# A change to a kernel

A Trainium2 kernel in raw Bass. Each change is traced through the code before it is run; then its result is given, and at the end why.

## The inputs

From the reference program:

~~~python
kernel_name = 'mk_recurrent_d1_jaxref_r4_a3bbb2'
~~~

The reference program's inputs, by name, type and shape:

~~~text
L0_attn_hidden_states: float32 [4, 1024, 512]
L0_attn_Wq: float32 [512, 2048]
L0_attn_Wk: float32 [512, 2048]
L0_attn_Wv: float32 [512, 2048]
L0_attn_Wb: float32 [512, 16]
L0_attn_bb: float32 [16]
L0_attn_Wg: float32 [512, 2048]
L0_attn_Wo: float32 [2048, 512]
L0_attn_qconv_w: float32 [2048, 4]
L0_attn_qconv_b: float32 [2048]
L0_attn_kconv_w: float32 [2048, 4]
L0_attn_kconv_b: float32 [2048]
L0_attn_qn_w: float32 [128]
L0_attn_qn_b: float32 [128]
L0_attn_kn_w: float32 [128]
L0_attn_kn_b: float32 [128]
L0_ffn_w_r: float32 [512]
L0_ffn_b_r: float32 []
L0_ffn_w1: float32 [512, 2048]
L0_ffn_b1: float32 [2048]
L0_ffn_w2: float32 [2048, 512]
L0_ffn_b2: float32 [512]
~~~

## The kernel

This version passes the check below. Parts that the changes do not touch are left out, as marked.

~~~python
from contextlib import ExitStack
import numpy as np
import concourse.bass as bass
from concourse import mybir
ALU = mybir.AluOpType
ACT = mybir.ActivationFunctionType
F32 = mybir.dt.float32
F32R = mybir.dt.float32r
I32 = mybir.dt.int32
P = 128
EPS = 1e-5
BANK = 512
class Shapes:
    def __init__(self, x, wq, wb, qn_w, w1):
        self.B, self.L, self.D = x.shape
# ... lines 16 to 19 left out
        self.KC = self.D // P
        self.NC = self.L // P
        self.HALVES = self.L // BANK
        self.SEL = self.L // 2
        self.ST = self.SEL // P
        self.N = self.B * self.H
        self.BLK = self.F // P
# ... lines 27 to 29 left out
def after(eng, sem, n):
    if isinstance(n, int) and n <= 0:
        return
    eng.wait_ge(sem, n)
# ... lines 34 to 40 left out
def row(ap, n):
    return ap[n] if isinstance(n, int) else ap[bass.ds(n, 1)].squeeze(0)
def stage_tokens(nc, s, a, scratch, keep):
    B, L, D, H, KC, NC = s.B, s.L, s.D, s.H, s.KC, s.NC
    ROUTER = 32
    with ExitStack() as ctx:
        def sb(name, shape, dt=F32):
            return ctx.enter_context(nc.sbuf_tensor("tk_" + name, shape, dt))
        def two(name, shape, dt=F32):
            return [sb(f"{name}{i}", shape, dt) for i in range(2)]
        def sem(name):
            return ctx.enter_context(nc.semaphore("tk_" + name))
# ... lines 53 to 78 left out
        S = {n: sem(n) for n in names.split()}
        x_loaded = [[sem(f"x_loaded{i}_{half}") for half in range(2)] for i in range(2)]
        w_recurrence, w_loaded = keep["w_raw"], keep["w_loaded"]
        x_rows = a["x"].rearrange("b (c p) d -> b p c d", p=P)
# ... lines 83 to 87 left out
        def _(sp):
            def load_x(par, b):
                for half in range(2):
                    chunks = slice(half * NC // 2, (half + 1) * NC // 2)
                    sp.dma_start(x_in[par][:, chunks], x_rows[b][:, chunks]).then_inc(x_loaded[par][half], 16)
            with nc.allow_non_contiguous_dma("small constants"):
                load_x(0, B - 1)
                sp.dma_start(w_raw[:, :, 0:H], a["wb"].rearrange("(k p) h -> p k h", p=P)).then_inc(S["consts_loaded"], 16)
                sp.dma_start(w_raw[:, :, ROUTER:ROUTER + 1], a["w_r"].rearrange("(k p o) -> p k o", p=P, o=1)
                             ).then_inc(S["consts_loaded"], 16)
                sp.dma_start(bias[0:H], a["bb"].rearrange("(h o) -> h o", o=1)).then_inc(S["consts_loaded"], 16)
                sp.dma_start(bias[ROUTER:ROUTER + 1], a["b_r"].rearrange("(h o) -> h o", o=1)
                             ).then_inc(S["consts_loaded"], 16)
                load_x(1, B - 2)
            for n, b, par in sequences:
# ... lines 103 to 105 left out
                elif b == 1:
                    for i in range(2):
                        for j, name in enumerate(("wq", "wk", "wv")):
                            sp.dma_start(w_recurrence[i][:, j], a[name].rearrange("(k p) n -> p k n", p=P)[:, :, i * P:(i + 1) * P]
                                         ).then_inc(w_loaded[i], 16)
# ... lines 111 to 121 left out
            for stored in ("score_stored", "decay_stored", "cum_stored"):
                sp.wait_ge(S[stored], 16 * B)
            for stored in ("hi_stored", "lo_stored"):
                sp.wait_ge(S[stored], 16 * (B - 1))
        @block.gpsimd
        def _(pool):
            nc.gpsimd.memset(minus_half[:], -0.5).then_inc(S["consts_set"], 1)
            nc.gpsimd.memset(w_hi[:].bitcast(F32), 0.0).then_inc(S["consts_set"], 1)
            nc.gpsimd.memset(w_lo[:].bitcast(F32), 0.0).then_inc(S["consts_set"], 1)
            nc.gpsimd.memset(keep["ident"][:], 0.0).then_inc(S["consts_set"], 1)
            nc.gpsimd.memset(inside[:], 1.0).then_inc(S["consts_set"], 1)
            pool.wait_ge(S["consts_set"], 5)
            nc.gpsimd.affine_select(out=keep["ident"][:], in_=keep["ident"][:], compare_op=ALU.not_equal,
                                    fill=1.0, base=0, pattern=[[-1, P]], channel_multiplier=1
                                    ).then_inc(S["consts_set"], 1)
            nc.gpsimd.memset(inside[:].rearrange("h (c t) -> h c t", t=P)[:, :, 0:1], 0.0).then_inc(S["consts_set"], 1)
# ... lines 138 to 140 left out
            pool.wait_ge(w_loaded[0], 16 * 3)
# ... lines 142 to 146 left out
        def _(act):
            act.wait_ge(S["consts_loaded"], 64)
            act.wait_ge(S["consts_set"], 3)
# ... lines 150 to 152 left out
            def normalise(n, par):
                act.wait_ge(S["shift_done"], n + 1)
                act.wait_ge(S["rstd_done"], n + 1)
                after(act, S["t_done"], KC * n)
                for c in range(NC):
                    last = nc.scalar.activation(xn[:, c], x_in[par][:, c], ACT.Identity,
                                                bias=shift[par][:, c:c + 1], scale=rstd[par][:, c:c + 1])
                last.then_inc(S["xn_done"], 1)
# ... lines 161 to 176 left out
        def _(dve):
# ... lines 178 to 207 left out
            dve.wait_ge(S["consts_set"], 7)
            for n, b, par in sequences:
# ... lines 210 to 222 left out
                nc.vector.tensor_tensor(decay[:], one_minus[:], inside[:], ALU.mult).then_inc(S["decay_done"], 1)
# ... lines 224 to 230 left out
                nc.vector.tensor_copy(keep["beta_steps"][:, :, b * H:(b + 1) * H], ps_tok[:]).then_inc(S["tok_done"], 1)
        @block.tensor
        def _(pe):
            pe.wait_ge(S["consts_set"], 6)
            for n, b, par in sequences:
# ... lines 236 to 247 left out
                for half in range(s.HALVES):
                    cols = slice(half * BANK, (half + 1) * BANK)
                    for k in range(KC):
                        nc.tensor.matmul(ps_gate[:, cols], w_hi[:, k], xt_hi[:, k, cols], start=k == 0, stop=False)
                        nc.tensor.matmul(ps_gate[:, cols], w_hi[:, k], xt_lo[:, k, cols], start=False, stop=False)
                        last = nc.tensor.matmul(ps_gate[:, cols], w_lo[:, k], xt_hi[:, k, cols],
                                                start=False, stop=k == KC - 1)
                last.then_inc(S["gate_mm"], 1)
                pe.wait_ge(S["beta_done"], n + 1)
                after(pe, S["tok_done"], n)
# ... lines 258 to 263 stand in the diff
        self.nc, self.s, self.keep = nc, s, keep
        self.x = a["x"].rearrange("b l d -> (b l) d")
        self.ids = sb("ids", [P, s.B, s.ST], I32)
        self.x_rows = sb("x_rows", [P, s.ST, s.D])
# ... lines 268 to 273 left out
        names = "ids_loaded minus_half_set x_loaded x_kept stats_done mean_done var_done rstd_done shift_done xn_done"
        self.S = {n: ctx.enter_context(nc.semaphore("kept_" + n)) for n in names.split()}
    def load_ids(self, sp, scratch):
        s = self.s
        rows = scratch["ids"].rearrange("(b h p t) o -> h p b (t o)", p=P, t=s.ST, h=s.L // s.SEL)[0]
        sp.dma_start(self.ids[:], rows).then_inc(self.S["ids_loaded"], 16)
# ... lines 280 to 291 left out
        nc, s, S = self.nc, self.s, self.S
# ... lines 293 to 312 left out
                                     ).then_inc(self.S["rstd_done"], 1)
    def shifts(self, dve, b):
        dve.wait_ge(self.S["rstd_done"], b + 1)
# ... lines 316 to 326 stand in the diff
    B, L, H, KC, NC, N = s.B, s.L, s.H, s.KC, s.NC, s.N
    TAPS = a["qconv_w"].shape[1]
    PAD = TAPS - 1
    LAG_B, LAG_C, LAG_D = 1, 2, 3
    PEELED_PAIRS = 2
    PAIRS = N // 2
    PPS = s.PAIRS_PER_SEQ
    with ExitStack() as ctx:
        def sb(name, shape, dt=F32):
            return ctx.enter_context(nc.sbuf_tensor("rc_" + name, shape, dt))
        def two(name, shape, dt=F32):
            return [sb(f"{name}{i}", shape, dt) for i in range(2)]
        def sem(name):
            return ctx.enter_context(nc.semaphore("rc_" + name))
        ident = keep["ident"]
        xt_hi, xt_lo = keep["xt_hi"], keep["xt_lo"]
# ... lines 343 to 350 stand in the diff
        k_cm = two("k_cm", [P, L])
        k_state = two("k_state", [P, NC, P])
        v_beta = two("v_beta", [P, NC, P])
        decay_all = two("decay_all", [P, L])
        cum_all = two("cum_all", [P, L])
        dmat = two("dmat", [P, NC, P])
# ... lines 357 to 359 left out
        o_sb = two("o_sb", [P, NC, P])
# ... lines 361 to 374 left out
        ps_proj = ctx.enter_context(nc.psum_tensor("rc_ps_proj", [P, 2, L], F32))
        ps_work = ctx.enter_context(nc.psum_tensor("rc_ps_work", [P, 2, L], F32))
        names = """consts_loaded consts_set v_half
            q_projected k_projected v_projected q_raw k_raw q_tap k_tap q_conv k_conv q_silu k_silu v_copied
            q_turned k_turned q_tok k_tok stats_q stats_k small_done rstd_done shift_done q_normed k_normed
# ... lines 380 to 382 left out
        S = {n: sem(n) for n in names.split()}
        S["w_split"], w_loaded = keep["w_split"], keep["w_loaded"]
        xt_loaded = [sem(f"xt_loaded{i}") for i in range(2)]
# ... lines 386 to 392 stand in the diff
        o_rows = scratch["o"].rearrange("(c p) n -> p c n", p=P)
        W_PARTS, CONV_PARTS = 3, 4
        class At:
            def __init__(self, u, par, lag=0):
# ... lines 397 to 399 left out
                self.live = not isinstance(self.i, int) or 0 <= self.i < N
        def after_step(eng, name, i, per=1, part=None):
            if isinstance(i, int):
# ... lines 403 to 405 left out
            eng.wait_ge(S[name], per * i + (per if part is None else part))
        def after_pair(eng, semaphore, pair, per=16):
            if isinstance(pair, int) and pair < 0:
                return
            eng.wait_ge(semaphore, per * pair + per)
# ... lines 411 to 423 left out
        def _(sp):
            def load_weights(pair, head):
                for par in range(2):
                    after(sp, S["w_split"], 2 * (2 * pair + par - 1))
                    for j in range(W_PARTS):
                        sp.dma_start(w_raw[par][:, j], w_views[j][:, :, bass.ds((head + par) * P, P)]
                                     ).then_inc(w_loaded[par], 16)
# ... lines 431 to 443 left out
            with nc.allow_non_contiguous_dma("per-channel constants"):
                for half in range(s.HALVES):
                    sp.sem_inc(xt_loaded[half], 32)
                for j in range(2):
                    for n, name in enumerate((("qn_w", "qn_b"), ("kn_w", "kn_b"))[j]):
                        sp.dma_start(norm[:, j, n:n + 1], a[name].rearrange("(n o) -> n o", o=1)
                                     ).then_inc(S["consts_loaded"], 16)
                sp.dma_start(score_tok[:], scratch["score"].rearrange("b (c p) -> p (b c)", p=P)
                             ).then_inc(S["consts_loaded"], 16)
                load_constants(0, 0, 0)
                with sp.Fori(0, B - 1) as b:
# ... lines 455 to 458 left out
                    for half in range(s.HALVES):
                        cols = slice(half * BANK, (half + 1) * BANK)
                        sp.wait_ge(S[("v_half", "v_projected")[half]], b * H + H)
                        for part, name in ((xt_hi, "xt_hi"), (xt_lo, "xt_lo")):
                            sp.dma_start(part[:, :, cols].bitcast(F32), row(scratch[name], b + 1)[:, :, cols]
                                         ).then_inc(xt_loaded[half], 16)
                    load_constants((b + 1) * PPS, 0, b + 1)
# ... lines 466 to 471 stand in the diff
        def _(pool):
            nc.gpsimd.memset(minus_half[:], -0.5).then_inc(S["consts_set"], 1)
            nc.gpsimd.memset(raw[0][:, 0:PAD], 0.0).then_inc(S["consts_set"], 1)
            nc.gpsimd.memset(raw[1][:, 0:PAD], 0.0).then_inc(S["consts_set"], 1)
            for c in range(NC):
                last = nc.gpsimd.tensor_copy(chunk_ident[:, c], ident[:])
            last.then_inc(S["consts_set"], 1)
            nc.gpsimd.iota(token_row[:], pattern=[[1, L]], base=0, channel_multiplier=0,
                           allow_small_or_imprecise_dtypes=True).then_inc(S["consts_set"], 1)
            nc.gpsimd.iota(token_col[:], pattern=[[0, B], [P, NC]], base=0, channel_multiplier=1,
                           allow_small_or_imprecise_dtypes=True).then_inc(S["consts_set"], 1)
            nc.gpsimd.iota(first_slot[:], pattern=[[L, B], [0, NC]], base=0, channel_multiplier=0,
                           allow_small_or_imprecise_dtypes=True).then_inc(S["consts_set"], 1)
# ... lines 485 to 492 left out
            def step(u, par):
                B_, D_, nxt = At(u, par, LAG_B), At(u, par, LAG_D), At(u, par, -1)
# ... lines 495 to 528 left out
            pool.wait_ge(S["scattered"], 16 * PAIRS)
        @block.scalar
        def _(act):
            act.wait_ge(S["consts_loaded"], 16 * 5)
            act.wait_ge(S["consts_set"], 7)
# ... lines 534 to 542 left out
            def step(u, par):
                A_, B_, C_, D_ = (At(u, par, lag) for lag in (0, LAG_B, LAG_C, LAG_D))
                proj_of = lambda pos: ps_proj[:, (par + pos) % 2]
                def ready(j, name_in, name_out, out):
# ... lines 547 to 552 left out
                    nc.scalar.activation(out[:], work(par, j), ACT.Identity,
                                         bias=norm[:, j, 1:2], scale=norm[:, j, 0:1]).then_inc(S[name_out], 1)
                def own_raw(j):
                    n = "qk"[j]
                    after_step(act, n + "_projected", A_.i)
                    after_step(act, n + "_conv", A_.i - 1, PAD)
                    nc.scalar.activation(raw[j][:, PAD:], proj_of(j), ACT.Copy).then_inc(S[n + "_raw"], 1)
                def tap(j):
                    n = "qk"[j]
# ... lines 562 to 568 stand in the diff
                    n = "qk"[j]
                    after_step(act, n + "_turned", B_.i)
                    after_step(act, n + "_back", B_.i - 1)
                    nc.scalar.activation(tok[j][:], work(par, 2 + j), ACT.Copy).then_inc(S[n + "_tok"], 1)
# ... lines 573 to 579 stand in the diff
                    silu(0)
                if A_.live:
                    own_raw(0)
                if C_.live:
                    ready(1, "k_back", "k_ready", k_cm[C_.par])
                if B_.live:
# ... lines 586 to 598 left out
                if A_.live:
                    after_step(act, "v_projected", A_.i)
                    after_step(act, "v_turned", A_.i - 2)
                    nc.scalar.activation(v_cm[par][:], proj_of(2), ACT.Copy).then_inc(S["v_copied"], 1)
                if D_.live:
# ... lines 604 to 607 left out
                    act.dma_start(o_rows[:, :, bass.ds(D_.i * P, P)], o_sb[D_.par][:]).then_inc(o_stored[D_.par], 16)
                if B_.live:
                    after_step(act, "rstd_done", B_.i)
                    after_step(act, "shift_done", B_.i)
                    for c in range(NC):
                        last = nc.scalar.activation(tok[1][:, c], tok[1][:, c], ACT.Identity,
                                                    bias=small[:, 7, 1, c:c + 1], scale=small[:, 6, 1, c:c + 1])
                    last.then_inc(S["k_normed"], 1)
# ... lines 616 to 623 stand in the diff
            dve.wait_ge(S["consts_set"], 7)
            def work(par, pos):
                return ps_work[:, (par + pos) % 2]
            def chunks(ap):
                return ap.rearrange("p (c t) -> p c t", t=P)
            def step(u, par):
                A_, B_, C_, D_ = (At(u, par, lag) for lag in (0, LAG_B, LAG_C, LAG_D))
                def convolve(j):
                    n = "qk"[j]
                    after_step(dve, n + "_raw", B_.i)
                    after_step(dve, n + "_tap", B_.i)
# ... lines 635 to 642 stand in the diff
                    after_step(dve, n + "_tok", B_.i)
                    for c in range(NC):
                        last = nc.vector.bn_stats(stats[:, j, c], tok[j][:, c])
                    last.then_inc(S["stats_" + n], 1)
                def variance():
                    m_even, q_even, m_odd, q_odd = (stats[:, :, :, n] for n in (1, 2, 4, 5))
                    after_step(dve, "stats_q", B_.i)
                    after_step(dve, "stats_k", B_.i)
                    after_step(dve, "q_normed", B_.i - 1)
                    after_step(dve, "k_normed", B_.i - 1)
# ... lines 653 to 664 left out
                def normalise():
                    after_step(dve, "rstd_done", B_.i)
                    nc.vector.scalar_tensor_tensor(out=small[:, 7], in0=small[:, 0], scalar=-0.5, in1=small[:, 6],
                                                   op0=ALU.mult, op1=ALU.mult).then_inc(S["shift_done"], 1)
                    after_step(dve, "shift_done", B_.i)
                    for c in range(NC):
                        last = nc.vector.tensor_scalar(tok[0][:, c], tok[0][:, c], small[:, 6, 0, c:c + 1],
                                                       small[:, 7, 0, c:c + 1], ALU.mult, ALU.add)
                    last.then_inc(S["q_normed"], 1)
# ... lines 674 to 676 left out
                if C_.live:
                    after_pair(dve, decay_loaded[C_.par], C_.pair)
                    after_step(dve, "scores_done", C_.i - 2)
                    nc.vector.tensor_tensor_scan(dmat[C_.par][:].rearrange("p c t -> p (c t)"), decay_all[C_.par][:],
                                                 chunk_ident[:].rearrange("p c t -> p (c t)"), 0.0,
                                                 ALU.mult, ALU.add).then_inc(S["dmat_done"], 1)
# ... lines 683 to 714 left out
                if C_.live:
# ... lines 716 to 718 left out
                    gate = keep["beta_steps"][:, :, bass.ds(C_.i, 1)].to_broadcast([P, NC, P])
# ... lines 720 to 723 left out
            def ranks(u):
# ... lines 725 to 740 left out
                nc.vector.tensor_scalar(token_id[:], token_col[:, bass.ds(u, 1)], 1.0, first_slot[:, bass.ds(u, 1)],
                                        ALU.mult, ALU.add).then_inc(S["id_done"], 1)
# ... lines 743 to 745 left out
        def _(pe):
# ... lines 747 to 752 left out
            def step(u, par):
                A_, B_, C_, D_ = (At(u, par, lag) for lag in (0, LAG_B, LAG_C, LAG_D))
                def project(pos, half):
# ... lines 756 to 763 left out
                    if pos == 0:
                        pe.wait_ge(xt_loaded[half], (A_.i // H) * 32 + 32)
                    out = ps_proj[:, (par + pos) % 2, half * BANK:(half + 1) * BANK]
                    cols = slice(half * BANK, (half + 1) * BANK)
                    for k in range(KC):
                        hi, lo = w_hi[par][:, pos, k], w_lo[par][:, pos, k]
# ... lines 770 to 788 left out
                if B_.live:
                    after_step(pe, "q_silu", B_.i)
                    after_step(pe, "q_ready", C_.i)
                    turn(work(par, 2), lambda c: act_cm[0][:, c * P:(c + 1) * P]).then_inc(S["q_turned"], 1)
                if A_.live:
                    project(1, 0)
                if B_.live:
                    after_step(pe, "k_silu", B_.i)
                    after_step(pe, "k_ready", C_.i)
                    turn(work(par, 3), lambda c: act_cm[1][:, c * P:(c + 1) * P]).then_inc(S["k_turned"], 1)
# ... lines 799 to 833 left out
                if D_.live:
# ... lines 835 to 837 left out
                    for c in range(NC):
                        out = work(par, 8)[:, c * P:(c + 1) * P]
                        last = nc.tensor.matmul(out, scores[:, c], v_beta[D_.par][:, c], start=True, stop=c == 0)
                        if c:
# ... lines 842 to 848 stand in the diff
    tag = "gt_" if gated else "ff_"
    GROUP = 4
    GROUPS = BLK // GROUP
    WIDE = GROUP * P
    with ExitStack() as ctx:
        def sb(name, shape, dt=F32):
            return ctx.enter_context(nc.sbuf_tensor(tag + name, shape, dt))
        def two(name, shape, dt=F32):
            return [sb(f"{name}{i}", shape, dt) for i in range(2)]
        def sem(name):
            return ctx.enter_context(nc.semaphore(tag + name))
        ident = keep["ident"]
        up_hi = sb("up_hi", [P, GROUPS, KC, WIDE], F32R)
# ... lines 862 to 869 stand in the diff
        wide_hi = two("wide_hi", [P, SEL], F32R)
        wide_lo = two("wide_lo", [P, SEL], F32R)
# ... lines 872 to 879 stand in the diff
            result = sb("result", [P, ST, D])
            ids_f = sb("ids_f", [P, B, ST])
            seq_shift = sb("seq_shift", [P, B, ST])
            o_ids_f = sb("o_ids_f", [P, B, ST])
        ps_up = ctx.enter_context(nc.psum_tensor(tag + "ps_up", [P, 2, SEL], F32))
        ps_turn = ctx.enter_context(nc.psum_tensor(tag + "ps_turn", [P, 2, SEL], F32))
        ps_out = ctx.enter_context(nc.psum_tensor(tag + "ps_out", [P, ST, D], F32))
        names = """consts_loaded w_hi_done w_lo_done x_turned x_hi_done x_lo_done
            up_mm wide_done wide_hi_done wide_lo_done down_mm stored"""
# ... lines 889 to 903 stand in the diff
            return isinstance(b, int) and b == B - 1
# ... lines 905 to 940 stand in the diff
                    sp.dma_start(x_rows[:], row(kept_x, b)).then_inc(S["x_loaded"], 16)
                peeled(sp, 1, B, sequence)
            if not gated:
# ... lines 944 to 950 stand in the diff
            def gather(out, source, index):
                return nc.gpsimd.indirect_dma_start(out=out, out_offset=None, in_=source,
                                                    in_offset=bass.IndirectOffsetOnAxis(ap=index, axis=0))
            def gather_o(b, g):
                if b or g > 1:
                    pool.wait_ge(S["o_turned"], BLK * b + GROUP * (g - 1))
                into = o_rows[g % 2] if gated else keep["o_rows"]
                for t in range(ST):
                    gather(into[:, t], scratch["o"].rearrange("l (g w) -> (l g) w", w=WIDE),
                           o_ids[:, g, b, t:t + 1]).then_inc(o_gathered[g % 2], 16)
            def scatter(b):
# ... lines 962 to 964 left out
                for t in range(ST):
                    nc.gpsimd.indirect_dma_start(
                        out=a["out"].rearrange("b l d -> (b l) d"),
# ... lines 968 to 973 stand in the diff
                    gather_o(b, 1)
                    if b:
                        scatter(b - 1)
# ... lines 977 to 979 left out
                pool.wait_ge(S["stored"], 16 * ST * B)
            else:
                nc.gpsimd.iota(seq_shift[:], pattern=[[-(L * B - 1) * GROUPS, B], [0, ST]], base=0,
                               channel_multiplier=0, allow_small_or_imprecise_dtypes=True
                               ).then_inc(S["seq_shift_set"], 1)
# ... lines 985 to 996 stand in the diff
                after(act, S["up_mm"], BLK * b)
                for k in range(KC):
                    act.wait_ge(S["x_turned"], KC * b + k + 1)
                    nc.scalar.activation(xt_hi[:, k], ps_turn[:, k % 2], ACT.Copy).then_inc(S["x_hi_done"], 1)
            def normalise(b):
                act.wait_ge(kept.S["x_loaded"], 16 * (ST * b + ST))
# ... lines 1003 to 1009 stand in the diff
                split_x(b)
                for m in range(BLK):
                    if pieces and m % GROUP == 0 and m // GROUP + 1 < GROUPS:
                        for n in range(4):
# ... lines 1014 to 1021 stand in the diff
                                             bias=b1[:, m:m + 1]).then_inc(S["wide_done"], 1)
                    act.wait_ge(S["wide_done"], BLK * b + m + 1)
                    after(act, S["down_mm"], BLK * b + m - 1)
                    nc.scalar.activation(wide_hi[m % 2][:], wide[m % 2][:], ACT.Copy).then_inc(S["wide_hi_done"], 1)
                    if not gated and m == NORM_M and not is_last(b):
                        normalise(b + 1)
                    if gated and m == SILU_M:
# ... lines 1029 to 1038 stand in the diff
            sequence(B - 1)
# ... lines 1040 to 1046 stand in the diff
                dve.wait_ge(kept.S["ids_loaded"], 16)
                nc.vector.tensor_copy(ids_f[:], ids[:]).then_inc(S["ids_f_done"], 1)
                dve.wait_ge(S["ids_f_done"], 1)
                dve.wait_ge(S["seq_shift_set"], 1)
                nc.vector.scalar_tensor_tensor(out=o_ids_f[:], in0=ids_f[:], scalar=float(B * GROUPS),
                                               in1=seq_shift[:], op0=ALU.mult, op1=ALU.add
                                               ).then_inc(S["o_ids_f_done"], 1)
                dve.wait_ge(S["o_ids_f_done"], 1)
                for g in range(GROUPS):
                    last = nc.vector.tensor_scalar(o_ids[:, g], o_ids_f[:], float(g), None, ALU.add)
                last.then_inc(S["o_ids_done"], 1)
            def finish(b):
                dve.wait_ge(S["down_mm"], BLK * b + BLK)
                if gated:
                    dve.wait_ge(S["silu_done"], b + 1)
                    for t in range(ST):
# ... lines 1063 to 1069 stand in the diff
            def plus(b):
                dve.wait_ge(S["times_done"], ST * b + ST)
                dve.wait_ge(S["x_loaded"], 16 * b + 16)
                nc.vector.tensor_tensor(x_rows[:], x_rows[:], ffn, ALU.add).then_inc(S["plus_done"], 1)
            def sequence(b, pieces=False):
                for k in range(KC):
                    dve.wait_ge(S["x_hi_done"], KC * b + k + 1)
                    nc.vector.tensor_tensor(xt_lo[:, k], ps_turn[:, k % 2], xt_hi[:, k].bitcast(F32), ALU.subtract
# ... lines 1078 to 1080 left out
                for m in range(BLK):
                    if pieces and m % GROUP == 0 and m // GROUP + 1 < GROUPS:
                        for n in range(4):
                            split_piece(4 * (m // GROUP + 1) + n)
                    if gated:
                        dve.wait_ge(S["gate_done"], BLK * b + m + 1)
# ... lines 1087 to 1093 stand in the diff
                    nc.vector.tensor_tensor(wide_lo[m % 2][:], wide[m % 2][:], wide_hi[m % 2][:].bitcast(F32),
                                            ALU.subtract).then_inc(S["wide_lo_done"], 1)
                    if gated and m == PLUS_M and not pieces:
                        plus(b - 1)
                    if not gated and not is_last(b):
                        if m == STAT_M:
# ... lines 1100 to 1115 stand in the diff
        @block.tensor
        def _(pe):
            def turn_x(b, k):
                if gated and k < 2:
                    after(pe, S["wide_done"], BLK * b + k - 1)
                else:
                    after(pe, S["x_lo_done"], KC * b + k - 1)
                for t in range(ST):
                    last = nc.tensor.transpose(ps_turn[:, k % 2, t * P:(t + 1) * P],
                                               xn_rows[:, t, k * P:(k + 1) * P], ident[:])
                last.then_inc(S["x_turned"], 1)
            def up(b, m):
                g, j = divmod(m, GROUP)
                if isinstance(b, int) and b == 0 and j % HALF_G == 0:
                    pe.wait_ge(S["w_lo_done"], 4 * g + j // HALF_G + 1)
                after(pe, S["gate_done" if gated else "wide_done"], BLK * b + m - 1)
                for k in range(KC):
# ... lines 1133 to 1135 left out
                    hi, lo = (w[:, g, k, j * P:(j + 1) * P] for w in (up_hi, up_lo))
# ... lines 1137 to 1141 left out
                if gated:
# ... lines 1143 to 1146 left out
                    else:
                        pe.wait_ge(S["wide_done"], BLK * b + m - 1)
# ... lines 1149 to 1152 left out
            def down(b, m):
                g, j = divmod(m, GROUP)
                if isinstance(b, int) and b == 0 and j % HALF_G == 0:
                    pe.wait_ge(S["w_lo_done"], 4 * g + 2 + j // HALF_G + 1)
                pe.wait_ge(S["wide_hi_done"], BLK * b + m + 1)
                pe.wait_ge(S["wide_lo_done"], BLK * b + m + 1)
                for t in range(ST):
                    if m == 0:
                        after(pe, S["times_done" if gated else "result_done"], ST * (b - 1) + t + 1)
                    cols = slice(t * P, (t + 1) * P)
                    hi, lo = wide_hi[m % 2][:, cols], wide_lo[m % 2][:, cols]
# ... lines 1164 to 1167 left out
            def sequence(b):
                if gated:
                    pe.wait_ge(keep["xn_loaded"], 16 * b + 16)
                else:
                    pe.wait_ge(kept.S["xn_done"], b + 1)
# ... lines 1173 to 1194 left out
def build(nc, a):
    s = Shapes(a["x"], a["wq"], a["wb"], a["qn_w"], a["w1"])
    def dram(name, shape, dt=F32):
        return nc.dram_tensor("scratch_" + name, shape, dt).ap()
    scratch = {
# ... lines 1200 to 1202 left out
        "decay": dram("decay", [s.N, s.L]),
        "cum": dram("cum", [s.N, s.L]),
        "o": dram("o", [s.L, s.B * s.HD]),
        "ids": dram("ids", [s.B * s.L, 1], I32),
        "kept_x": dram("kept_x", [s.B * s.SEL, s.D]),
        "kept_xn": dram("kept_xn", [s.B * s.SEL, s.D]),
        "ffn": dram("ffn", [s.B * s.SEL, s.D]),
    }
# ... lines 1211 to 1237 stand in the diff
        stage_kept_tokens(nc, s, a, scratch, keep, kept, gated=True)
def kernel(**inputs):
    import concourse.bacc as bacc
# ... lines 1241 to 1252 left out
    result = run_bass_kernel_spmd(nc, [arrays], core_ids=[0])
    return result.results[0]["out"]
~~~

## The check

Each version is built for the chip and then run in the instruction-level simulator with its race detector on. The run must end, and the outputs must be finite and agree with the reference within bounds. A version can fail by a data race, a semaphore race, a deadlock, NaN or inf, wrong values, a read of memory that it has not written, or a refusal by the build. The simulator fills memory that was never written with NaN and refuses most reads of bytes that still belong to an earlier tile.

## Change 1, to the kernel above

~~~diff
--- before.py
+++ after.py
@@ -258,6 +258,15 @@
                 for c in range(NC):
                     last = nc.tensor.transpose(ps_tok[:, c], beta[:, c * P:(c + 1) * P], keep["ident"][0:H, 0:H])
                 last.then_inc(S["tok_mm"], 1)
+def weight_piece(s, a, keep, gated, n):
+    up, down = (a["wg"], a["wo"]) if gated else (a["w1"], a["w2"])
+    g, part = divmod(n, 4)
+    first = (4 * g + 2 * (part % 2)) * P
+    place = keep["staging"][:, n % 2]
+    if part < 2:
+        return up.rearrange("(k p) n -> p k n", p=P)[:, :, first:first + 2 * P], place
+    return (down[first:first + 2 * P, :].rearrange("(m p) n -> p m n", p=P),
+            place.rearrange("p k w -> p (k w)").rearrange("p (m d) -> p m d", d=s.D))
 class KeptRows:
     def __init__(self, nc, s, a, ctx, keep):
         sb = lambda name, shape, dt=F32: ctx.enter_context(nc.sbuf_tensor("kept_" + name, shape, dt))
@@ -316,11 +325,11 @@
         self.nc.vector.scalar_tensor_tensor(out=self.shift[:], in0=self.mean_var[:, :, 0], scalar=-1.0,
                                             in1=self.rstd[:], op0=ALU.mult, op1=ALU.mult
                                             ).then_inc(self.S["shift_done"], 1)
-    def normalise(self, act, b, xn_rows):
+    def normalise(self, act, b):
         act.wait_ge(self.S["shift_done"], b + 1)
         act.wait_ge(self.S["rstd_done"], b + 1)
         for t in range(self.s.ST):
-            last = self.nc.scalar.activation(xn_rows[:, t], self.x_rows[:, t], ACT.Identity,
+            last = self.nc.scalar.activation(self.keep["xn_rows"][:, t], self.x_rows[:, t], ACT.Identity,
                                              bias=self.shift[:, t:t + 1], scale=self.rstd[:, t:t + 1])
         last.then_inc(self.S["xn_done"], 1)
 def stage_recurrence(nc, s, a, scratch, keep, kept):
@@ -343,8 +352,8 @@
         w_raw, w_hi, w_lo = keep["w_raw"], keep["w_hi"], keep["w_lo"]
         conv = two("conv", [P, 2, TAPS + 1])
         norm = sb("norm", [P, 2, 2])
-        raw = [sb("raw_q", [P, PAD + L]), sb("raw_k", [P, PAD + L])]
-        act_cm = [sb("act_q", [P, L]), sb("act_k", [P, L])]
+        raw = [keep["raw"][:, j * (PAD + L):(j + 1) * (PAD + L)] for j in range(2)]
+        act_cm = [keep["xn_rows"][:].rearrange("p t d -> p (t d)")[:, j * L:(j + 1) * L] for j in range(2)]
         tok = [sb("tok_q", [P, NC, P]), sb("tok_k", [P, NC, P])]
         v_cm = two("v_cm", [P, L])
         q_cm = two("q_cm", [P, L])
@@ -386,7 +395,7 @@
         conv_loaded = [sem(f"conv_loaded{i}") for i in range(2)]
         decay_loaded = [sem(f"decay_loaded{i}") for i in range(2)]
         cum_loaded = [sem(f"cum_loaded{i}") for i in range(2)]
-        o_stored = [sem(f"o_stored{i}") for i in range(2)]
+        o_stored = keep["o_stored"]
         w_views = [a[n].rearrange("(k p) n -> p k n", p=P) for n in ("wq", "wk", "wv")]
         conv_w = [a["qconv_w"], a["kconv_w"]]
         conv_b = [a["qconv_b"].rearrange("(n o) -> n o", o=1), a["kconv_b"].rearrange("(n o) -> n o", o=1)]
@@ -466,6 +475,11 @@
                 with sp.Fori(0, PPS - 1) as hp:
                     load_weights((B - 1) * PPS + hp + 1, hp * 2 + 2)
                     load_constants((B - 1) * PPS + hp + 1, hp * 2 + 2, B - 1)
+                sp.wait_ge(S["q_conv"], PAD * N)
+                sp.wait_ge(S["k_conv"], PAD * N)
+                for n in range(2):
+                    source, staged = weight_piece(s, a, keep, False, n)
+                    sp.dma_start(staged, source).then_inc(keep["piece_loaded"][False][n], 16)
                 sp.wait_ge(S["scattered"], 16 * PAIRS)
                 kept.load_ids(sp, scratch)
         @block.gpsimd
@@ -562,7 +576,7 @@
                     if j == 0:
                         after_pair(act, conv_loaded[par], A_.pair, 16 * CONV_PARTS)
                     after_step(act, n + "_turned", A_.i - 1)
-                    nc.scalar.activation(act_cm[j][:], proj_of(j), ACT.Identity,
+                    nc.scalar.activation(act_cm[j], proj_of(j), ACT.Identity,
                                          bias=conv[par][:, j, TAPS:TAPS + 1],
                                          scale=conv[par][:, j, PAD:TAPS]).then_inc(S[n + "_tap"], 1)
                 def tokens(j):
@@ -573,7 +587,7 @@
                 def silu(j):
                     n = "qk"[j]
                     after_step(act, n + "_conv", B_.i, PAD)
-                    nc.scalar.activation(act_cm[j][:], act_cm[j][:], ACT.Silu).then_inc(S[n + "_silu"], 1)
+                    nc.scalar.activation(act_cm[j], act_cm[j], ACT.Silu).then_inc(S[n + "_silu"], 1)
                 if C_.live:
                     ready(0, "q_back", "q_ready", q_cm[C_.par])
                 if B_.live:
@@ -616,8 +630,8 @@
             def work(par, pos):
                 return ps_work[:, (par + pos) % 2]
             steps(act, step)
-            for par in range(2):
-                act.wait_ge(o_stored[par], 16 * PAIRS)
+            act.wait_ge(S["k_turned"], N)
+            kept.normalise(act, 0)
         @block.vector
         def _(dve):
             dve.wait_ge(S["consts_loaded"], 16 * 5)
@@ -635,8 +649,8 @@
                     for t in range(PAD):
                         if t:
                             after_step(dve, n + "_conv", B_.i, PAD, t)
-                        nc.vector.scalar_tensor_tensor(out=act_cm[j][:], in0=raw[j][:, t:t + L],
-                                                       scalar=conv[B_.par][:, j, t:t + 1], in1=act_cm[j][:],
+                        nc.vector.scalar_tensor_tensor(out=act_cm[j], in0=raw[j][:, t:t + L],
+                                                       scalar=conv[B_.par][:, j, t:t + 1], in1=act_cm[j],
                                                        op0=ALU.mult, op1=ALU.add).then_inc(S[n + "_conv"], 1)
                 def statistics(j):
                     n = "qk"[j]
@@ -842,7 +856,6 @@
                             last = nc.tensor.matmul(out, q_cum[:, c * P:(c + 1) * P], states[:, c - 1],
                                                     start=False, stop=True)
                     last.then_inc(S["outputs_mm"], 1)
-            pe.wait_ge(S["consts_set"], 4)
             steps(pe, step)
 def stage_kept_tokens(nc, s, a, scratch, keep, kept, gated):
     B, L, H, KC, ST, SEL, BLK, D = s.B, s.L, s.H, s.KC, s.ST, s.SEL, s.BLK, s.D
@@ -862,8 +875,7 @@
         up_lo = sb("up_lo", [P, GROUPS, KC, WIDE], F32R)
         down_hi = sb("down_hi", [P, GROUPS, GROUP, D], F32R)
         down_lo = sb("down_lo", [P, GROUPS, GROUP, D], F32R)
-        staging = sb("staging", [P, 2, KC, WIDE // 2])
-        xn_rows, x_rows, ids = keep["xn_rows"], kept.x_rows, kept.ids
+        staging, xn_rows, x_rows, ids = keep["staging"], keep["xn_rows"], kept.x_rows, kept.ids
         xt_hi = sb("xt_hi", [P, KC, SEL], F32R)
         xt_lo = sb("xt_lo", [P, KC, SEL], F32R)
         wide = two("wide", [P, SEL])
@@ -872,8 +884,8 @@
         o_ids = keep["o_ids"]
         if gated:
             o_rows = [keep["o_rows"], sb("o_rows1", [P, ST, WIDE])]
-            gate = two("gate", [P, SEL])
-            ffn = staging[:].rearrange("p i k w -> p (i k w)").rearrange("p (t d) -> p t d", d=D)
+            gate = sb("gate", [P, SEL])
+            ffn = staging.rearrange("p i k w -> p (i k w)").rearrange("p (t d) -> p t d", d=D)
         else:
             b1 = sb("b1", [P, BLK])
             b2 = sb("b2", [P, D])
@@ -889,15 +901,13 @@
         names += """ x_loaded o_turned gate_done ffn_loaded silu_done times_done plus_done""" if gated else """
             xn_kept result_done seq_shift_set ids_f_done o_ids_f_done o_ids_done"""
         S = {n: sem(n) for n in names.split()}
-        w_loaded = [sem(f"w_loaded{i}") for i in range(2)]
+        w_loaded = keep["piece_loaded"][gated]
         o_gathered = keep["o_gathered"]
-        up_w, down_w = (a["wg"], a["wo"]) if gated else (a["w1"], a["w2"])
-        up_view = up_w.rearrange("(k p) n -> p k n", p=P)
-        down_view = down_w.rearrange("(m p) n -> p m n", p=P)
         PIECES = 4 * GROUPS
         HALF_W, HALF_G = WIDE // 2, GROUP // 2
         by_rank = lambda name: scratch[name].rearrange("(b p t) d -> b p t d", p=P, t=ST)
         ffn_rows, kept_x, kept_xn = by_rank("ffn"), by_rank("kept_x"), by_rank("kept_xn")
+        ffn_stored = keep["ffn_stored"]
         STAT_M, SHIFT_M, NORM_M = 4, 6, 9
         PLUS_M, SILU_M = 2, 13
         def is_last(b):
@@ -905,36 +915,41 @@
         def piece(n):
             g, part = divmod(n, 4)
             half = part % 2
+            staged = weight_piece(s, a, keep, gated, n)[1]
             if part < 2:
                 cols = slice(half * HALF_W, (half + 1) * HALF_W)
-                return (up_view[:, :, g * WIDE + half * HALF_W:g * WIDE + (half + 1) * HALF_W],
-                        staging[:, n % 2], up_hi[:, g, :, cols], up_lo[:, g, :, cols])
+                return staged, up_hi[:, g, :, cols], up_lo[:, g, :, cols]
             blocks = slice(half * HALF_G, (half + 1) * HALF_G)
-            staged = staging[:, n % 2].rearrange("p k w -> p (k w)").rearrange("p (m d) -> p m d", d=D)
-            return (down_view[:, g * GROUP + half * HALF_G:g * GROUP + (half + 1) * HALF_G, :],
-                    staged, down_hi[:, g, blocks], down_lo[:, g, blocks])
+            return staged, down_hi[:, g, blocks], down_lo[:, g, blocks]
         block = ctx.enter_context(nc.Block())
         @block.sync
         def _(sp):
             with nc.allow_non_contiguous_dma("per-channel constants"):
-                for n in range(PIECES):
-                    after(sp, S["w_lo_done"], n - 1)
-                    sp.dma_start(piece(n)[1], piece(n)[0]).then_inc(w_loaded[n % 2], 16)
-                    if n == 1 and not gated:
+                for n in range(2, PIECES):
+                    sp.wait_ge(S["w_lo_done"], n - 1)
+                    source, staged = weight_piece(s, a, keep, gated, n)
+                    sp.dma_start(staged, source).then_inc(w_loaded[n % 2], 16)
+                    if n == 3 and not gated:
                         sp.dma_start(b1[:], a["b1"].rearrange("(m p) -> p m", p=P)).then_inc(S["consts_loaded"], 16)
                         sp.dma_start(b2[:], a["b2"].partition_broadcast(P)).then_inc(S["consts_loaded"], 16)
                 if not gated:
+                    for n in range(2):
+                        sp.wait_ge(S["w_lo_done"], PIECES)
+                        source, staged = weight_piece(s, a, keep, True, n)
+                        sp.dma_start(staged, source).then_inc(keep["piece_loaded"][True][n], 16)
                     sp.dma_start(a["out"].rearrange("b l d -> (b l) d"),
                                  a["x"].rearrange("b l d -> (b l) d")).then_inc(keep["out_copied"], 16)
                 def sequence(b):
                     if not gated:
                         sp.wait_ge(S["result_done"], ST * b + ST)
-                        sp.dma_start(row(ffn_rows, b), result[:]).then_inc(S["stored"], 16)
+                        sp.dma_start(row(ffn_rows, b), result[:]).then_inc(ffn_stored, 16)
                         return
                     if not (isinstance(b, int) and b == 0):
                         sp.wait_ge(S["x_turned"], KC * b)
                         sp.dma_start(xn_rows[:], row(kept_xn, b)).then_inc(keep["xn_loaded"], 16)
                     sp.wait_ge(S["w_lo_done"], PIECES)
+                    if isinstance(b, int) and b == 0:
+                        sp.wait_ge(ffn_stored, 16 * B)
                     after(sp, S["plus_done"], b)
                     sp.dma_start(ffn, row(ffn_rows, b)).then_inc(S["ffn_loaded"], 16)
                     after(sp, S["stored"], 16 * ST * b)
@@ -944,7 +959,6 @@
                 sp.wait_ge(S["x_turned"], KC * B)
                 sp.wait_ge(S["xn_kept"], 16 * B)
                 sp.dma_start(xn_rows[:], kept_xn[0]).then_inc(keep["xn_loaded"], 16)
-                sp.wait_ge(S["stored"], 16 * B)
                 sp.wait_ge(kept.S["x_kept"], 16 * B)
         @block.gpsimd
         def _(pool):
@@ -968,6 +982,7 @@
                         out_offset=bass.IndirectOffsetOnAxis(ap=ids[:, b, t:t + 1], axis=0),
                         in_=x_rows[:, t], in_offset=None).then_inc(S["stored"], 16)
             if gated:
+                pool.wait_ge(ffn_stored, 16 * B)
                 for b in range(B):
                     if b:
                         gather_o(b, 0)
@@ -985,12 +1000,14 @@
                 for b in range(1, B):
                     kept.gather(pool, b)
                     kept.rstd_of(pool, b)
+                for stored in keep["o_stored"]:
+                    pool.wait_ge(stored, 16 * (s.N // 2))
                 pool.wait_ge(S["o_ids_done"], 1)
                 gather_o(0, 0)
         @block.scalar
         def _(act):
             def split_piece(n):
-                _, staged, hi, _ = piece(n)
+                staged, hi, _ = piece(n)
                 act.wait_ge(w_loaded[n % 2], 16 * (n // 2 + 1))
                 nc.scalar.activation(hi, staged, ACT.Copy).then_inc(S["w_hi_done"], 1)
             def split_x(b):
@@ -1003,7 +1020,9 @@
                 act.dma_start(row(kept_x, b), x_rows[:]).then_inc(kept.S["x_kept"], 16)
                 after(act, S["x_turned"], KC * b)
                 after(act, S["xn_kept"], 16 * b)
-                kept.normalise(act, b, xn_rows)
+                kept.normalise(act, b)
+                keep_normalised(b)
+            def keep_normalised(b):
                 act.wait_ge(kept.S["xn_done"], b + 1)
                 act.dma_start(row(kept_xn, b), xn_rows[:]).then_inc(S["xn_kept"], 16)
             def sequence(b, pieces=False):
@@ -1014,8 +1033,8 @@
                             split_piece(4 * (m // GROUP + 1) + n)
                     act.wait_ge(S["up_mm"], BLK * b + m + 1)
                     if gated:
-                        after(act, S["wide_done"], BLK * b + m - 1)
-                        nc.scalar.activation(gate[m % 2][:], ps_up[:, m % 2], ACT.Silu).then_inc(S["gate_done"], 1)
+                        after(act, S["wide_done"], BLK * b + m)
+                        nc.scalar.activation(gate[:], ps_up[:, m % 2], ACT.Silu).then_inc(S["gate_done"], 1)
                     else:
                         after(act, S["wide_lo_done"], BLK * b + m - 1)
                         nc.scalar.activation(wide[m % 2][:], ps_up[:, m % 2], ACT.Gelu_apprx_tanh,
@@ -1029,10 +1048,14 @@
                         act.wait_ge(S["ffn_loaded"], 16 * b + 16)
                         nc.scalar.activation(ffn, ffn, ACT.Silu).then_inc(S["silu_done"], 1)
             if not gated:
-                normalise(0)
-                act.wait_ge(S["consts_loaded"], 32)
+                act.dma_start(kept_x[0], x_rows[:]).then_inc(kept.S["x_kept"], 16)
+                keep_normalised(0)
             for n in range(4):
                 split_piece(n)
+            if not gated:
+                for stored in keep["o_stored"]:
+                    act.wait_ge(stored, 16 * (s.N // 2))
+                act.wait_ge(S["consts_loaded"], 32)
             sequence(0, True)
             with act.Fori(1, B - 1) as b:
                 sequence(b)
@@ -1040,7 +1063,7 @@
         @block.vector
         def _(dve):
             def split_piece(n):
-                _, staged, hi, lo = piece(n)
+                staged, hi, lo = piece(n)
                 dve.wait_ge(S["w_hi_done"], n + 1)
                 nc.vector.tensor_tensor(lo, staged, hi.bitcast(F32), ALU.subtract).then_inc(S["w_lo_done"], 1)
             def o_indices():
@@ -1063,7 +1086,7 @@
                         nc.vector.tensor_tensor(ffn[:, t], ps_out[:, t], ffn[:, t], ALU.mult
                                                 ).then_inc(S["times_done"], 1)
                 else:
-                    after(dve, S["stored"], 16 * b)
+                    after(dve, ffn_stored, 16 * b)
                     for t in range(ST):
                         nc.vector.tensor_tensor(result[:, t], ps_out[:, t], b2[:], ALU.add
                                                 ).then_inc(S["result_done"], 1)
@@ -1087,7 +1110,7 @@
                         dve.wait_ge(S["o_turned"], BLK * b + m + 1)
                         after(dve, S["wide_hi_done"], BLK * b + m - 1)
                         after(dve, S["wide_lo_done"], BLK * b + m - 1)
-                        nc.vector.tensor_tensor(wide[m % 2][:], ps_turn[:, m % 2], gate[m % 2][:], ALU.mult
+                        nc.vector.tensor_tensor(wide[m % 2][:], ps_turn[:, m % 2], gate[:], ALU.mult
                                                 ).then_inc(S["wide_done"], 1)
                     dve.wait_ge(S["wide_hi_done"], BLK * b + m + 1)
                     after(dve, S["down_mm"], BLK * b + m - 1)
@@ -1100,16 +1123,16 @@
                             kept.statistics(dve, b + 1)
                         if m == SHIFT_M:
                             kept.shifts(dve, b + 1)
+            for n in range(4):
+                split_piece(n)
             if not gated:
                 dve.wait_ge(S["consts_loaded"], 32)
-            for n in range(4):
-                split_piece(n)
             sequence(0, True)
+            if not gated:
+                o_indices()
             with dve.Fori(1, B - 1) as b:
                 sequence(b)
             sequence(B - 1)
-            if not gated:
-                o_indices()
             finish(B - 1)
             if gated:
                 plus(B - 1)
@@ -1211,27 +1234,34 @@
     with ExitStack() as ctx:
         keep = {
             "ident": ctx.enter_context(nc.sbuf_tensor("ident", [P, P], F32)),
-            "beta_steps": ctx.enter_context(nc.sbuf_tensor("beta_steps", [P, s.NC, s.N], F32)),
             "carrier_dve": ctx.enter_context(nc.semaphore("carrier_dve")),
             "carrier_pe": ctx.enter_context(nc.semaphore("carrier_pe")),
             "carrier_sp": ctx.enter_context(nc.semaphore("carrier_sp")),
             "carrier_pool": ctx.enter_context(nc.semaphore("carrier_pool")),
             "w_loaded": [ctx.enter_context(nc.semaphore(f"w_loaded{i}")) for i in range(2)],
             "w_split": ctx.enter_context(nc.semaphore("w_split")),
+            "piece_loaded": [[ctx.enter_context(nc.semaphore(f"piece_loaded{stage}_{i}")) for i in range(2)]
+                             for stage in (3, 4)],
+            "o_stored": [ctx.enter_context(nc.semaphore(f"o_stored{i}")) for i in range(2)],
+            "ffn_stored": ctx.enter_context(nc.semaphore("ffn_stored")),
             "xn_loaded": ctx.enter_context(nc.semaphore("xn_loaded")),
             "o_gathered": [ctx.enter_context(nc.semaphore(f"o_gathered{i}")) for i in range(2)],
             "out_copied": ctx.enter_context(nc.semaphore("out_copied")),
         }
         kept = KeptRows(nc, s, a, ctx, keep)
+        raw_width = s.L + a["qconv_w"].shape[1] - 1
+        keep["raw"] = ctx.enter_context(nc.sbuf_tensor("raw", [P, 2 * raw_width], F32))
+        keep["staging"] = keep["raw"][:, 0:2 * s.L].rearrange("p (i k w) -> p i k w", i=2, k=s.KC)
+        keep["xn_rows"] = ctx.enter_context(nc.sbuf_tensor("xn_rows", [P, s.ST, s.D], F32))
         with ExitStack() as first_stages:
             for part in ("xt_hi", "xt_lo"):
                 keep[part] = first_stages.enter_context(nc.sbuf_tensor(part, [P, s.KC, s.L], F32R))
+            keep["beta_steps"] = first_stages.enter_context(nc.sbuf_tensor("beta_steps", [P, s.NC, s.N], F32))
             for part, dt in (("w_raw", F32), ("w_hi", F32R), ("w_lo", F32R)):
                 keep[part] = [first_stages.enter_context(nc.sbuf_tensor(f"{part}{i}", [P, 3, s.KC, P], dt))
                               for i in range(2)]
             stage_tokens(nc, s, a, scratch, keep)
             stage_recurrence(nc, s, a, scratch, keep, kept)
-        keep["xn_rows"] = ctx.enter_context(nc.sbuf_tensor("xn_rows", [P, s.ST, s.D], F32))
         keep["o_rows"] = ctx.enter_context(nc.sbuf_tensor("o_rows", [P, s.ST, s.D], F32))
         keep["o_ids"] = ctx.enter_context(nc.sbuf_tensor("o_ids", [P, s.HD // s.D, s.B, s.ST], I32))
         stage_kept_tokens(nc, s, a, scratch, keep, kept, gated=False)
~~~

### Trace

1. The diff, in order.
   - New `weight_piece`: a DRAM source and a place in `keep["staging"]`.
   - `KeptRows.normalise` writes `keep["xn_rows"]`.
   - Recurrence: `raw` becomes views of `keep["raw"]`, `act_cm` views of `xn_rows`, and `o_stored` moves to `keep`.
   - Recurrence SP loads pieces 0 and 1 after `q_conv`/`k_conv`. ACT drops its `o_stored` waits and normalises sequence 0. PE drops `consts_set` 4.
   - Last stages: `staging` is shared, `gate` is single, `w_loaded` is `piece_loaded`, and `ffn_stored` replaces `stored` for the ffn rows.
   - SP: pieces start at 2, constants load at n == 3, pieces 0 and 1 of the gated stage load early, and the final `stored` wait goes.
   - Pool, ACT and DVE: `o_stored` and `ffn_stored` waits are added or moved, and `o_indices` moves earlier.
   - `build`: `beta_steps` goes under `first_stages`; `raw` and `xn_rows` are allocated earlier.

2. Shapes. `ps_up`, `ps_turn` and `ps_out` fit eight banks with SEL = 512, ST = 4, D = 512, so L = 1024, NC = 8 and KC = 4. `SILU_M` = 13 points to BLK = 16 and GROUPS = 4. `xn_rows` holds 4*512 = 2048 words, exactly two L-wide `act_cm` views. `staging` takes `raw[:, 0:2048]` as [2, 4, 256]. The view `place.rearrange(... "p (m d) -> p m d", d=s.D)` gives 1024 = 2*512. The columns `(4 * g + 2 * half) * P` equal the old `g * WIDE + half * HALF_W`. These agree.

3. Can piece 0 or 1 overwrite `raw` while it is read? `convolve` is its printed reader and increments `q_conv`/`k_conv` PAD times per step. SP waits for `PAD * N` on both, and each `own_raw` write precedes the conv that reads it. Closed by `sp.wait_ge(S["k_conv"], PAD * N)`.

4. Can `kept.normalise(act, 0)` overwrite `act_cm` early? PE reads it in the q and k turns. ACT waits `k_turned` N, and its own `tokens(0)` has waited `q_turned` for the last step. The DVE writes precede `silu`. It also needs `shift_done` >= 1. The next stage runs `gather` and `rstd_of` only for `range(1, B)` and `statistics` for b + 1, so sequence 0 must already be produced in the recurrence, in lines left out. None of those engines needs a later ACT instruction in the printed text. Closed.

5. Piece counts. `split_piece(2)` waits `w_loaded[0]` >= 32: 16 from the recurrence and 16 from SP at n = 2, which needs `w_lo_done` 1. Piece 3 needs `w_lo_done` 2. ACT and DVE split pieces 0 and 1 without waiting for constants, then SP issues 2, 3, `b1` and `b2`. No cycle. The gated pieces 0 and 1 wait `w_lo_done` 16, after all staging reads. The gated stage's own sequence starts again at n = 2 with `w_lo_done` 1. Closed.

6. `o_sb` may still be read by DMA when the next stage reuses its space. Offsets from the base of `first_stages`: xt 32K, `beta_steps`, weights 36K, then nine printed groups of 8K (`tok` to `dmat`) put `o_sb` above 140K. In the next stage `o_rows` 8K, `o_ids` and 128K of up/down end near 136K, so the first four splits stay below it. `xt_hi` follows, written after ACT's `o_stored` wait, and `xt_lo` is behind `x_hi_done`. `b1` starts near 164K and has no such wait. Whether `o_sb` reaches there depends on recurrence lines 357 to 359, left out, so that stays open.

7. Single `gate`. ACT writes gate m after `wide_done` BLK*b + m, which follows DVE's read of gate m - 1. For m = 0, b = 0 the wait is empty; for m = 1 it is 1; for m = 15, 16b + 15. DVE's product m needs only `gate_done` m + 1. No deadlock.

8. `ffn_stored`. DVE waits 16*b before rewriting `result`, so its DMAs follow each other. The last DMA, for B - 1, is no longer waited for in the plain stage: the removed line is `sp.wait_ge(S["stored"], 16 * B)`. The DRAM read is covered by SP's `ffn_stored` 16*B. What of the SBUF source, `result`, whose space the gated stage reuses?

9. Both instances allocate the same list through `wide_lo`; call the next offset X. Plain: `b1` 64 bytes, `b2` 2048, `result` X+2112 to X+10304. Gated: `o_rows1` X to X+8192, `gate` X+8192 to X+10240. On stack-like reuse both overlap `result`. For `o_rows1`, pool's first gated line `pool.wait_ge(ffn_stored, 16 * B)` closes it.

10. For `gate`, ACT's first write waits `up_mm` 1 and an empty `wide_done`. `up_mm` leads back to `w_lo_done` and to `xn_loaded`, neither of which waits on `ffn_stored`. SP's `ffn_stored` wait comes after `w_lo_done` 16, and pool's wait delays `o` only from group 1 on, needed from m = 4. No semaphore therefore orders the last `result` read before gate m = 0.

11. One thing weighs against that. The `xn_rows` load follows the ffn store on SP's queue, and PE waits it. The Trainium skill, DMA: Bandwidth & Descriptors, says that within one queue of one engine a later descriptor's completion implies earlier reads are finished. With both at 128 partitions, the silicon read would probably be over. The same page says the ordering an author has is the completion semaphore, so a detector following semaphores sees two unordered accesses.

12. Remaining places. Pool waits both `o_stored` before `gather_o(0, 0)`, and `o_indices` runs after `seq_shift` and `ids_loaded`. PE's `consts_set` 4 guarded pads and `chunk_ident`, whose printed readers are DVE and whose DVE wait of 7 stands. No fault there.

13. Weighing. The value flow and counts hold. The exposed access is ACT's first `gate` write over the tail of `result`, whose last store lost its wait; only queue order stands between them. The `b1` load over `o_sb` is a lesser unknown. A data race is slightly more likely than a pass.

Verdict before the run: it fails with a data race (chance of passing: 46 in 100).

### Result

The version passed the check.

## Why change 1 passed

A near version failed with a data race:

~~~text
RaceCondition: Single-core race (core 0)
WRITE(ff_wide0) without proper synchronization with prior op READ(rc_o_sb0) that updates o_stored0 to 512, but this WRITE only waited on o_stored0 >= 496. The prior op is SDMA packets on HWDGE queue of Activation (qActDynamicHW) engines 0,1,2,3,4,5,6,7,8,9,10,11,12,13,14,15 (#190 on engine 0).
Prior Instruction I-1534 : ACT DMACopy wait:S[rc_outputs_done]>=63 out=[dt.float32@scratch_o_set+7936:[[8192, 128], [1048576, 8], [1, 128]]] in=[dt.float32@rc_o_sb0_set:[[1024, 128], [128, 8], [1, 128]]] queue=qActDynamicHW mode=Copy oob_is_err=True cce_op=AluOpType.bypass single_packet=False ant_dge_precooked=True  update:S[o_stored0]+=16
[cut]
~~~

From that version to this one:

~~~diff
--- before.py
+++ after.py
@@ -983,4 +983,5 @@
                         in_=x_rows[:, t], in_offset=None).then_inc(S["stored"], 16)
             if gated:
+                pool.wait_ge(ffn_stored, 16 * B)
                 for b in range(B):
                     if b:
@@ -1053,4 +1054,6 @@
                 split_piece(n)
             if not gated:
+                for stored in keep["o_stored"]:
+                    act.wait_ge(stored, 16 * (s.N // 2))
                 act.wait_ge(S["consts_loaded"], 32)
             sequence(0, True)
~~~

The change removes the recurrence's closing wait, `act.wait_ge(o_stored[par], 16 * PAIRS)`, so output stores from `o_sb` may still be reading when the next stage starts. That stage's `wide0` reuses bytes of `rc_o_sb0`, as the near version's message shows: `WRITE(ff_wide0)` against a DMA read that brings `o_stored0` to 512, while the write had only waited for 496.

The line that keeps it right is `act.wait_ge(stored, 16 * (s.N // 2))`, placed before `sequence(0, True)`. ACT writes `wide` in that sequence, so every `o_sb` store has ended first. The near version lacks exactly this loop. The deciding rule comes from the message: a write must wait for the full completion count of the DMA still reading those bytes, or be ordered after that read in another way; the DMA page says likewise that only the full count shows a DMA finished.

The near version also lacks `pool.wait_ge(ffn_stored, 16 * B)`. Its message names only the first fault, so what that line prevents is not run; likely it keeps the gated gather into `o_rows1` off `result`, still being stored.

For `gate` over `result`, the printed order is on SP: `sp.dma_start(row(ffn_rows, b), result[:])` precedes the `xn_rows` load that PE waits for before `up_mm`. No report came; which rule of the detector accepted it is not shown.

On a chip. No chip run of this version is shown, and a pass in the simulator leaves that open.

The trace in hindsight. Steps 10, 11 and 13 went wrong. Step 11 assumed that "a detector following semaphores sees two unordered accesses", though steps 10 and 11 had between them found the chain: the store of `result`, the later `xn_rows` load on SP's queue, PE's `xn_loaded` wait, `up_mm`, then `gate`. The DMA page says that when a later descriptor on one engine's queue completes, an earlier one has finished reading, and this hazard is a write after a read. That was a reason to rank it low. The overlap itself rests on assumed stack-like reuse and is not run.

Step 6 reached the right buffer, `o_sb`, and the right wait, but closed it only for `xt_hi` and `xt_lo`. It did not set `wide` against the same line, although `wide` is written inside `sequence(0, True)`, after the wait. It left `b1` open: SP loads it with no `o_stored` wait. The passing version has that line and drew no report; no printed line orders it, so only the layout can.

Step 7 says that DVE's product m "needs only `gate_done` m + 1". The printed lines also wait for `o_turned`, `wide_hi_done` and `wide_lo_done`; its conclusion of no deadlock stands.

To carry over. When a stage's closing wait on its output DMAs moves into the next stage, check each buffer that reuses the DMA's source bytes against the new wait. For a write over a DMA's source, a later DMA that has completed on the same queue of every DMA engine the read used is evidence that the read has ended; on the SP and ACT queues, a later DMA that uses fewer of those engines is not.
